# A change to a kernel

A Trainium2 kernel in raw Bass. Each change is traced through the code before it is run; then its result is given, and at the end why.

## The inputs

From the reference program:

~~~python
kernel_name = 'mk_xattn_ffn_d4_seqx_r4_b090d6'
~~~

The reference program's inputs, by name, type and shape:

~~~text
x: float32 [2, 1024, 256]
ctx_1024: float32 [2, 77, 256]
fside_Bx16xSxS2_0: float32 [2, 16, 1024, 77]
mask_Bx1xS2_ik0: int32 [2, 1, 77]
mask_Bx1xSxS2_bf0: bool [2, 1, 1024, 77]
L0_xattn_Wq: float32 [1024, 256]
L0_xattn_bq: float32 [1024]
L0_xattn_Wk: float32 [1024, 256]
L0_xattn_bk: float32 [1024]
L0_xattn_Wv: float32 [1024, 256]
L0_xattn_bv: float32 [1024]
L0_xattn_Wo: float32 [256, 1024]
L0_xattn_bo: float32 [256]
L0_ffn_W_in: float32 [256, 1024]
L0_ffn_b_in: float32 [1024]
L0_ffn_W_out: float32 [1024, 256]
L0_ffn_b_out: float32 [256]
L1_xattn_Wq: float32 [256, 256]
L1_xattn_Wk: float32 [256, 256]
L1_xattn_Wv: float32 [256, 256]
L1_xattn_Wo: float32 [256, 256]
L1_xattn_W1: float32 [1024, 256]
L1_xattn_b1: float32 [1024]
L1_xattn_W2: float32 [256, 1024]
L1_xattn_b2: float32 [256]
L1_xattn_g1: float32 [256]
L1_xattn_be1: float32 [256]
L1_xattn_g2: float32 [256]
L1_xattn_be2: float32 [256]
L1_ffn_ln1_g: float32 [256]
L1_ffn_ln1_b: float32 [256]
L1_ffn_w_qkv: float32 [256, 768]
L1_ffn_b_qkv: float32 [768]
L1_ffn_w_o: float32 [256, 256]
L1_ffn_b_o: float32 [256]
L1_ffn_ln2_g: float32 [256]
L1_ffn_ln2_b: float32 [256]
L1_ffn_gate_w: float32 [256, 8]
L1_ffn_gate_b: float32 [8]
L1_ffn_W1: float32 [8, 256, 1024]
L1_ffn_b1: float32 [8, 1024]
L1_ffn_W2: float32 [8, 1024, 256]
L1_ffn_b2: float32 [8, 256]
L2_ffn_Wg: float32 [256, 8]
L2_ffn_bg: float32 [8]
L2_ffn_W1: float32 [8, 256, 1024]
L2_ffn_b1: float32 [8, 1024]
L2_ffn_W2: float32 [8, 1024, 256]
L2_ffn_b2: float32 [8, 256]
L3_xattn_wq: float32 [256, 256]
L3_xattn_bq: float32 [256]
L3_xattn_wk: float32 [256, 256]
L3_xattn_bk: float32 [256]
L3_xattn_wv: float32 [256, 256]
L3_xattn_bv: float32 [256]
L3_xattn_wo: float32 [256, 256]
L3_xattn_bo: float32 [256]
L3_ffn_Wr: float32 [256, 8]
L3_ffn_br: float32 [8]
L3_ffn_W1: float32 [8, 256, 1024]
L3_ffn_W2: float32 [8, 1024, 256]
~~~

## The kernel

This version passes the check below. Parts that the changes do not touch are left out, as marked.

~~~python
from contextlib import ExitStack, nullcontext
import concourse.bass as bass
from concourse import mybir
ALU = mybir.AluOpType
ACT = mybir.ActivationFunctionType
F32 = mybir.dt.float32
BF16 = mybir.dt.bfloat16
F16 = mybir.dt.float16
I32 = mybir.dt.int32
U8 = mybir.dt.uint8
AX = mybir.AxisListType.X
P = 128
BATCH, SEQ, D = 2, 1024, 256
TOK = BATCH * SEQ
NT = TOK // P
KD = D // P
KEYS = 77
MAIN = 64
REST = KEYS - MAIN
HEADS, DK = 16, 16
FF = 1024
FB = FF // P
EXPERTS = 8
CH = 512
NCH = TOK // CH
ROW = D + EXPERTS
PLACES = (EXPERTS * NT + 2) * P
RING = 4
EPS = 1e-5
NEG = -1e9
SEM_RANGES = (range(130, 178), range(178, 226))
LONG_SEMS = 226
EXPERT_BASE = 98272
ROUND = 12582912.0
class Core:
    def __init__(self, nc, ctx, dram):
        self.nc, self.dram = nc, dram
        sb = lambda name, shape, dt=F32: ctx.enter_context(nc.sbuf_tensor(name, shape, dt))
        self.x = sb("x_resid", [P, NT, D])
        self.rows = sb("x_norm", [P, NT, ROW])
        self.xn = self.rows[:, :, 0:D]
        self.xnT = sb("x_normT", [P, KD, TOK])
        self.ctxT = sb("ctxT_sb", [P, KD, BATCH * KEYS])
        self.ident = sb("ident", [P, P])
        self.stats, self.moments, self.rstd = sb("stats", [P, NT, 6]), sb("moments", [P, NT, 2]), sb("rstd", [P, NT])
        self.half = sb("minus_half", [P, 1])
        self.ps = ctx.enter_context(nc.psum_tensor("banks", [P, 8, CH], F32))
        self.side, self.taken, self.long = 0, 0, LONG_SEMS
        self.arrivals = {}
        self.expert_in = [self.lasting_semaphore(f"expert_in{v}") for v in range(4)]
        self.stream_stored, self.stores = self.lasting_semaphore("stream_stored"), 0
        self.reloaded, self.reloads = [self.lasting_semaphore(f"reloaded{g}") for g in range(NCH)], 0
    def lasting_semaphore(self, name):
        self.long += 1
        return self.nc.alloc_semaphore(name=name, num=self.long - 1)
    def arrival_counter(self, name):
        if name not in self.arrivals:
            self.arrivals[name] = [self.lasting_semaphore(f"{name}_in"), 0]
        return self.arrivals[name]
    def keep_busy(self, pe, bank, times):
        for _ in range(times):
            pe.matmul(self.ps[:, bank, 0:2 * P], self.ident[:], self.ident[:].unsqueeze(1).broadcast_to([P, 2, P]), start=True, stop=True)
    def store_stream(self, sp, stream, g):
        own = slice(4 * g, 4 * g + 4)
        sp.dma_start(stream.rearrange("(t p) d -> p t d", p=P)[:, own], self.x[:, own]).then_inc(self.stream_stored, 16)
        self.stores += 16
    def semaphore(self, ctx, name):
        s = self.nc.alloc_semaphore(name=name, num=SEM_RANGES[self.side][self.taken])
# ... lines 69 to 78 stand in the diff
    nc, dram = core.nc, core.dram
    core.inputs_in = core.lasting_semaphore("inputs_in")
    nc.sync.dma_start(core.x[:], dram["x"].rearrange("b (t p) d -> p (b t) d", p=P)).then_inc(core.inputs_in, 16)
    nc.sync.dma_start(core.ident[:], dram["identity"]).then_inc(core.inputs_in, 16)
    nc.sync.dma_start(core.ctxT[:], dram["ctxT"].rearrange("(k p) n -> p k n", p=P)).then_inc(core.inputs_in, 16)
class Loads:
    def __init__(self, core, ctx, name, counter=None):
        self.core, self.ctx, self.name = core, ctx, name
        self.counter, self.total, self.target = core.arrival_counter(counter or name), 0, None
        self.arrived = self.counter[0]
        self.at = {}
    def place(self, n, shape, dt=F32):
        self.at[n] = self.ctx.enter_context(self.core.nc.sbuf_tensor(f"{self.name}_{n}", shape, dt))
        self.total += 16
    def place_at(self, n, ap):
        self.at[n] = ap
        self.total += 16
    def fetch(self, eng, n, source):
        if self.target is None:
            self.counter[1] += self.total
            self.target = self.counter[1]
        eng.dma_start(self.at[n][:], source).then_inc(self.arrived, 16)
    def wait(self, eng):
        eng.wait_ge(self.arrived, self.target)
    def __getitem__(self, n):
        return self.at[n]
def layer_norm(core, name, src, dst, dstT=None, affineT=None, gain=None, shift=None, first=False, fetch=None, arrivals=None):
    nc = core.nc
    with ExitStack() as ctx:
        sb = lambda n, shape, dt=F32: ctx.enter_context(nc.sbuf_tensor(f"{name}_{n}", shape, dt))
        sem = lambda n: core.semaphore(ctx, f"{name}_{n}")
        stats, moments = sb("stats", [P, NT, 6]), sb("moments", [P, NT, 2])
        std, rstd = sb("std", [P, NT]), sb("rstd", [P, NT])
        stats_done, moments_done, std_done, rstd_done = sem("stats"), sem("moments"), sem("std"), sem("rstd")
        tile_normed, transposed, evacuated, gains_in = sem("normed"), sem("transposed"), sem("evac"), sem("gains")
        affine_done = sem("affine")
        if affineT is not None:
            gT, sT = affineT["gain"], affineT["shift"]
        if gain is not None:
            g_bc, s_bc = sb("gain", [P, D]), sb("shift", [P, D])
        block = core.stage(ctx)
        @block.sync
        def _(sp):
            if fetch is not None:
                fetch(sp)
            if gain is not None:
                sp.dma_start(g_bc[:], bcast(gain, P)).then_inc(gains_in, 16)
                sp.dma_start(s_bc[:], bcast(shift, P)).then_inc(gains_in, 16)
                sp.wait_ge(gains_in, 32)
        def evacuate(eng, is_act, g, k):
            out, in_ = dstT[:, k, g * CH:(g + 1) * CH], core.ps[:, 2 * g + k, :]
            if affineT is not None:
                if is_act:
                    return eng.activation(out, in_, ACT.Identity, bias=sT[:, k:k + 1], scale=gT[:, k:k + 1])
                return eng.tensor_scalar(out, in_, gT[:, k:k + 1], sT[:, k:k + 1], ALU.mult, ALU.add)
            return eng.copy(out, in_) if is_act else eng.tensor_copy(out, in_)
        @block.vector
        def _(dve):
            if first:
                dve.wait_ge(core.inputs_in, 48)
            for t in range(NT):
                if arrivals is not None and t % 4 == 0:
                    dve.wait_ge(arrivals[t // 4], 16 * core.reloads)
                dve.bn_stats(stats[:, t, :], src[:, t, :]).then_inc(stats_done, 1)
            for t in range(NT):
                dve.wait_ge(stats_done, t + 1)
                dve.bn_aggr(moments[:, t, :], stats[:, t, :]).then_inc(moments_done, 1)
            dve.wait_ge(moments_done, NT)
            dve.tensor_scalar(moments[:, :, 1], moments[:, :, 1], EPS, None, ALU.add).then_inc(moments_done, 1)
            dve.wait_ge(std_done, 1)
            dve.reciprocal(rstd[:], std[:]).then_inc(rstd_done, 1)
            dve.wait_ge(rstd_done, 1)
            for t in range(NT):
                dve.tensor_scalar(dst[:, t, :], src[:, t, :], moments[:, t, 0:1], rstd[:, t:t + 1],
                                  ALU.subtract, ALU.mult).then_inc(tile_normed, 1)
            if gain is not None:
                dve.wait_ge(gains_in, 32)
                dve.wait_ge(tile_normed, NT)
                dve.tensor_tensor(dst[:], dst[:], g_bc[:].unsqueeze(1).broadcast_to([P, NT, D]), ALU.mult).then_inc(affine_done, 1)
                dve.wait_ge(affine_done, 1)
# ... lines 159 to 187 left out
def transpose_tokens(core, name, src, dstT):
    nc = core.nc
    with ExitStack() as ctx:
        transposed = core.semaphore(ctx, f"{name}_transposed")
        evacuated = core.semaphore(ctx, f"{name}_evac")
        block = core.stage(ctx)
# ... lines 194 to 211 left out
class RoutingConstants:
    def __init__(self, core, ctx):
        self.core, self.dram, self.loads = core, core.dram, Loads(core, ctx, "route")
        sb = lambda n, shape, dt=F32: ctx.enter_context(core.nc.sbuf_tensor(f"route_{n}", shape, dt))
# ... lines 216 to 219 left out
        self.ones, self.before, self.lanes = sb("ones", [P, P], BF16), sb("before_b", [P, P], BF16), sb("lanes", [P, P], F16)
# ... lines 221 to 223 left out
    def place_passing(self, ctx):
        sb = lambda n, shape: ctx.enter_context(self.core.nc.sbuf_tensor(f"route_{n}", shape, F32))
        self.loads.place_at("before", sb("before", [P, P]))
# ... lines 227 to 242 left out
        pool.tensor_copy(self.before[:], self.loads["before"][:]).then_inc(made, 1)
# ... lines 244 to 253 left out
class RoutedParams:
    def __init__(self, core, ctx, name, counter, gate_w, gate_b, b1=None, b2=None, affine=None):
        self.core, self.name, self.loads = core, name, Loads(core, ctx, f"{name}p", counter)
# ... lines 257 to 265 left out
        if b2 is not None:
            place("b2", [P, EXPERTS * D // P])
            sb = lambda n, shape, dt: ctx.enter_context(core.nc.sbuf_tensor(f"{name}_{n}", shape, dt))
# ... lines 269 to 302 left out
class Experts:
    def __init__(self, core, name, layer, w1, w2):
        self.core, self.name, self.w1_from, self.w2_from, self.base = core, name, w1, w2, 64 * layer
# ... lines 306 to 309 left out
    def keep(self, ctx, until):
        more = until - self.kept
        ctx.enter_context(self.core.nc.sbuf_tensor(f"{self.name}_kept{until}", [P, more, 2, KD * FF], F32, side="right"))
# ... lines 313 to 341 left out
class QuantisedWeights:
    def __init__(self, core, ctx):
        self.dram = core.dram
        sb = lambda n, shape, dt=F32: ctx.enter_context(core.nc.sbuf_tensor(f"qw_{n}", shape, dt))
# ... lines 346 to 359 left out
def query_softmax_attention(core, w, quant, route):
# ... lines 361 to 363 left out
    with ExitStack() as ctx:
        sb = lambda n, shape, dt=F32: ctx.enter_context(nc.sbuf_tensor(f"a0_{n}", shape, dt))
        sem = lambda n: core.semaphore(ctx, f"a0_{n}")
# ... lines 367 to 380 left out
        block = core.stage(ctx)
# ... lines 382 to 513 left out
def quantised_ffn(core, quant, fetch):
    nc, dram, ps = core.nc, core.dram, core.ps
    x, xn, xnT = core.x, core.xn, core.xnT
    with ExitStack() as ctx:
        sb = lambda n, shape, dt=F32: ctx.enter_context(nc.sbuf_tensor(f"q_{n}", shape, dt))
        sem = lambda n: core.semaphore(ctx, f"q_{n}")
# ... lines 520 to 528 left out
        stats_done, moments_done, std_done, rstd_done, tile_normed = sem("stats"), sem("moments"), sem("std"), sem("rstd"), sem("normed")
# ... lines 530 to 534 left out
        block = core.stage(ctx)
# ... lines 536 to 554 left out
        def _(dve):
# ... lines 556 to 590 left out
            dve.reciprocal(rstd[:], std[:]).then_inc(rstd_done, 1)
            dve.wait_ge(rstd_done, 1)
# ... lines 593 to 670 left out
    def __init__(self, core, ctx, name, counter, wqT, wkT, wvT, woT, mask=None, bq=None, bk=None, bv=None, bo=None):
# ... lines 672 to 707 left out
def headed_cross_attention(core, name, w, out, bias=None, arrivals=None, fetch=None, stream=None, experts=None, early=0):
# ... lines 709 to 713 left out
    with ExitStack() as ctx:
        sb = lambda n, shape, dt=F32: ctx.enter_context(nc.sbuf_tensor(f"{name}_{n}", shape, dt))
        sem = lambda n: core.semaphore(ctx, f"{name}_{n}")
# ... lines 717 to 743 left out
        stats_done, moments_done, eps_done, rstd_done, normed, xT_mm, xT_act, xT_dve, biased, v_raw, v_summed, out_stats = (
# ... lines 745 to 748 left out
        block = core.stage(ctx)
# ... lines 750 to 768 left out
        def _(pool):
# ... lines 770 to 775 left out
            if arrivals is not None:
                for g in range(NCH):
# ... lines 778 to 781 left out
                    pool.tensor_tensor(rstd[:, own], rstd[:, own], half[:].broadcast_to([P, 4]), ALU.pow).then_inc(rstd_done, 1)
                pool.wait_ge(rstd_done, NCH)
# ... lines 784 to 830 left out
        def _(dve):
# ... lines 832 to 852 left out
            def normed_tokens(g):
                if arrivals is not None:
                    dve.wait_ge(rstd_done, g + 1)
# ... lines 856 to 1133 left out
def plain_cross_attention(core, inputs, params, stream, experts, early):
    nc, dram, ps = core.nc, core.dram, core.ps
    x, xn, xnT = core.x, core.xn, core.xnT
    with ExitStack() as ctx:
        sb = lambda n, shape, dt=F32: ctx.enter_context(nc.sbuf_tensor(f"a2_{n}", shape, dt))
        sem = lambda n: core.semaphore(ctx, f"a2_{n}")
# ... lines 1140 to 1146 left out
        b2_split, b2_moved, masked, stats_done, moments_done, eps_done, rstd_done, normed, xT_mm, xT_sb = (
            sem(n) for n in ("b2_split", "b2_moved", "masked", "stats", "moments", "eps", "rstd", "normed", "xT_mm", "xT_sb"))
        s_mm, s_ready, max_done, below_done, exp_done, rs_done, pT_mm, pT_sb, y_mm, y_sb, share_sb, joined, out_stats, out_moments = (
            sem(n) for n in ("s_mm", "s_ready", "max", "below", "exp", "rs", "pT_mm", "pT_sb", "y_mm", "y_sb", "share", "joined", "out_stats", "out_moments"))
        block = core.stage(ctx)
        T_BANKS, S_BANK, P_BANK, Y_BANKS = (0, 1), 2, 3, (4, 5, 6, 7)
        @block.sync
        def _(sp):
# ... lines 1155 to 1162 left out
            for g in range(NCH):
                sp.wait_ge(joined, 3 * g + 3)
# ... lines 1165 to 1168 left out
        def _(pool):
            for g in range(NCH):
# ... lines 1171 to 1174 left out
                pool.tensor_tensor(rstd[:, own], rstd[:, own], half[:].broadcast_to([P, 4]), ALU.pow).then_inc(rstd_done, 1)
            params.split_output_bias(pool, b2_split)
            for g in range(NCH):
                for j in range(3):
                    n = 3 * g + j
                    pool.wait_ge(share_sb, n + 1)
                    pool.tensor_tensor(x[:, 4 * g + j, :], x[:, 4 * g + j, :], shares[:, n % 4, :], ALU.add).then_inc(joined, 1)
# ... lines 1182 to 1244 left out
        def _(act):
# ... lines 1246 to 1256 left out
            def weighted(g):
                act.wait_ge(rs_done, g + 1)
                for j in range(3):
                    n, t = 3 * g + j, 4 * g + j
                    act.wait_ge(y_mm, t + 1)
                    if n >= 4:
                        act.wait_ge(joined, n - 3)
# ... lines 1264 to 1282 left out
        def _(dve):
# ... lines 1284 to 1290 left out
            def normed_tokens(g):
                dve.wait_ge(rstd_done, g + 1)
# ... lines 1293 to 1307 left out
            def output_statistics(t):
                if t % 4 == 3:
                    dve.wait_ge(y_sb, t // 4 + 1)
                else:
                    dve.wait_ge(joined, 3 * (t // 4) + t % 4 + 1)
# ... lines 1313 to 1374 left out
def feed_forward_between_norms(core, name, w, after, func):
    nc, ps = core.nc, core.ps
    x, xn, xnT = core.x, core.xn, core.xnT
    with ExitStack() as ctx:
        sb = lambda n, shape, dt=F32: ctx.enter_context(nc.sbuf_tensor(f"{name}_{n}", shape, dt))
        sem = lambda n: core.semaphore(ctx, f"{name}_{n}")
# ... lines 1381 to 1397 left out
        block = core.stage(ctx)
# ... lines 1399 to 1569 left out
                    dve.wait_ge(n_stats, c + 1)
                    dve.bn_aggr(moments3[:, c, :], stats3[:, c, :]).then_inc(n_moments, 1)
                if has(b):
                    dve.wait_ge(x_stats, b + 1)
                    dve.bn_aggr(moments2[:, b, :], stats2[:, b, :]).then_inc(x_moments, 1)
                if has(d):
                    dve.wait_ge(n_rstd, d + 1)
                    if d >= 4:
                        dve.wait_ge(left_mm, d - 3)
                    dve.tensor_scalar(leaving[:, d % 4, :], xn[:, d, :], moments3[:, d, 0:1], rstd3[:, d:d + 1],
                                      ALU.subtract, ALU.mult).then_inc(left, 1)
def routed_layer(core, name, kind, src, stream, func, params, route, experts, fetched, ready, last=False):
    nc, dram, ps = core.nc, core.dram, core.ps
    x, xn, xnT = core.x, core.xn, core.xnT
    table = dram["scratch_rows"][0:TOK + 1, :]
    local = kind == "threshold"
    G = {"top2": 2, "threshold": EXPERTS, "top1": 1}[kind]
    S = min(G * NT + EXPERTS, EXPERTS * NT)
    W = NT if local else S
    COLS = G * W if local else W
    with ExitStack() as ctx:
        sb = lambda n, shape, dt=F32: ctx.enter_context(nc.sbuf_tensor(f"{name}_{n}", shape, dt))
        sem = lambda n: core.semaphore(ctx, f"{name}_{n}")
        experts.keep(ctx, EXPERTS)
        slot_of = lambda e: e * -1 + (EXPERTS - 1)
        biased, affine = params.b1_from is not None, params.affine is not None
        b1_sb = params["b1"] if biased else None
        wg_sb, bg_sb, wide_gate = params["wg"], params["bg"], sb("wide_gate", [P, KD, 32])
        rank, counting, earlier = route.rank, route.counting, route.earlier
        if affine:
            g_sb, s_sb = params["gain"], params["shift"]
        moments, rstd, half = core.moments, core.rstd, core.half
        ones_b, before_b, lanes_b, tokens = route.ones, route.before, route.lanes, route.tokens
        tiles_b = route.marked_tiles[:] if local else route.tiles[:, 0:W]
        if not local:
            m1, m2, r1, e2 = (sb(n, [P, NT]) for n in ("m1", "m2", "r1", "e2"))
        chosen = sb("chosen", [P, NT + 1, EXPERTS], BF16)
        tiles_of, start, ends = sb("tiles_of", [P, EXPERTS]), sb("start", [P, EXPERTS]), sb("ends", [P, EXPERTS])
        tile_at, lane_at = sb("tile_at", [P, G, NT], F16), sb("lane_at", [P, G, NT], F16)
        ids = sb("ids", [P, COLS + 4], I32)
        ends_of, room_of = sb("ends_of", [P, 1]), sb("room_of", [P, 1])
        lf = sb("lf", [1, 1])
        expert, column, last_pair_sb = sb("expert", [1, S + 2], I32), sb("column", [1, S + 4], I32), sb("last_pair", [1, 1], I32)
        rows, rowsT = sb("rows", [P, RING, ROW]), sb("rowsT", [P, 2, KD, P])
        hT, y = sb("hT", [P, 2, FB, P]), sb("y", [P, RING, D])
        weight, row_ids, bias = sb("weight", [P, RING]), sb("row_ids", [P, 2 * RING], I32), sb("bias", [P, 2, FB])
        opened, warm = sb("opened", [P, 1]), sb("warm", [P, 1])
        early = rows[:].rearrange("p v d -> p (v d)")
        lg, picks, slot = (early[:, a * NT * EXPERTS:b * NT * EXPERTS] for a, b in ((0, 1), (1, 3), (3, 4)))
        lg, slot = (v.rearrange("p (t e) -> p t e", e=EXPERTS) for v in (lg, slot))
        picks = picks.rearrange("p (g t e) -> p g t e", g=2, e=EXPERTS)
        t1, t2 = picks[:, 0], picks[:, 1]
        place, quot, by_mask = (early[:, a:a + n] for a, n in ((512, G * NT), (640, G * NT), (768, EXPERTS * EXPERTS)))
        place, quot = (v.rearrange("p (g t) -> p g t", t=NT) for v in (place, quot))
        by_mask = by_mask.rearrange("p (a b) -> p a b", a=EXPERTS)
        by_expert = early[:, 912:912 + EXPERTS]
        turned = rowsT[:].rearrange("p u k n -> p (u k n)")
        reached = turned[0:EXPERTS - 1, 0:S + 2]
        w8 = core.rows[:, :, D:D + EXPERTS]
        halfs = lambda v: v.bitcast(F16)
        lane_hits = halfs(xnT[:, 0, :]).rearrange("p (u n t) -> p u n t", u=2, t=NT)
        lanes_wide = halfs(xnT[:, 1, 0:P * NT // 2]).rearrange("p (n t) -> p n t", t=NT)
        tiles_wide = halfs(xnT[:, 1, P * NT // 2:(P + W) * NT // 2]).rearrange("p (w t) -> p w t", t=NT)
        tile_hits = halfs(y[:].rearrange("p v d -> p (v d)"))[:, 0:G * NT * W].rearrange("p (g w t) -> p g w t", g=G, t=NT)
        tokens_at = halfs(hT[:].rearrange("p u f n -> p (u f n)"))[:, 0:G * NT * W].rearrange("p (g w t) -> p g w t", g=G, t=NT)
        w1_tile = xnT[:].rearrange("p u (k f) -> p u k f", k=KD)
        eps_done, rstd_done, tile_normed, gate_wide = sem("eps"), sem("rstd"), sem("normed"), sem("gate_wide")
        transposed, evac_act, evac_dve = sem("transposed"), sem("evac_act"), sem("evac_dve")
        stored, made, x_in = sem("stored"), sem("made"), core.reloaded
        logits_sb, logits_mm, wide, ends_known, pairs_done, where_mm, where_done = (
            sem(n) for n in ("logits_sb", "logits_mm", "wide", "ends_known", "pairs", "where_mm", "where"))
        core.reloads += not last
        experts_ready = sem("experts_ready")
        g_mm, chain, act_in, act_out, w_done, chosen_done, rank_mm = (
            sem("g_mm"), sem("chain"), sem("act_in"), sem("act_out"), sem("w"), sem("chosen"), sem("rank_mm"))
        parts_done, lanes_done, table_mm, ids_done = sem("parts"), sem("lanes"), sem("table_mm"), sem("ids")
        ids_in, ids_seen, tail_in, y_free, y_taken, acc_in = (
            sem("ids_in"), sem("ids_seen"), sem("tail"), sem("y_free"), sem("y_taken"), sem("acc_in"))
        row_free = sem("row_free")
        rT_mm, rT_sb, h_mm, hT_sb, y_mm, y_sb, w1_in = (
# ... lines 1650 to 1656 stand in the diff
        turns_before = lambda g, own: sum(((c, k) in DVE_TURNS) == own for c in range(g + 1) for k in range(KD))
        STORED = 16 * (NCH + 1)
        PAIRS = 4
        def each_pair(eng, last_pair, step, finish=None):
            with eng.Fori(0, S // 2 // PAIRS) as g:
                with eng.If(g * PAIRS <= last_pair):
                    for q in range(PAIRS):
                        step(g * PAIRS + q, q)
                    if finish is not None:
                        with eng.If(last_pair < g * PAIRS + PAIRS):
                            finish()
        def each_tile(eng, step):
            last_pair = eng.value_load(last_pair_sb[:], min_val=0, max_val=S // 2 - 1)
            def pair(i, q):
                with eng.If(i <= last_pair):
                    for u in range(2):
                        step(i * 2 + u, u, 2 * q + u, i, last_pair)
            each_pair(eng, last_pair, pair)
            return last_pair
        @block.sync
        def _(sp):
            def arrived(e):
                experts.landed(sp, e)
                sp.sem_inc(experts_ready, 1)
            for g in range(NCH):
                sp.wait_ge(tile_normed, 4 * g + 4)
                sp.dma_start(table[g * CH:(g + 1) * CH, 0:D].rearrange("(t p) d -> p t d", p=P), xn[:, 4 * g:4 * g + 4]).then_inc(stored, 16)
            for e in range(fetched):
                arrived(e)
            for v in range(2):
                sp.wait_ge(rows_in[v], 16)
            for e in range(fetched, fetched + 2):
                experts.fetch(sp, e)
            for e in range(fetched, EXPERTS):
                arrived(e)
                if e + 2 < EXPERTS:
                    experts.fetch(sp, e + 2)
            sp.wait_ge(acc_in, 1)
            if not last:
                for g in range(NCH):
                    own = slice(4 * g, 4 * g + 4)
                    sp.dma_start(x[:, own], stream.rearrange("(t p) d -> p t d", p=P)[:, own]).then_inc(x_in[g], 16)
        @block.gpsimd
        def _(pool):
            for g in range(ready, NCH):
                own = slice(4 * g, 4 * g + 4)
                pool.tensor_scalar(rstd[:, own], moments[:, own, 1], EPS, None, ALU.add).then_inc(eps_done, 1)
                pool.wait_ge(eps_done, g - ready + 1)
                pool.tensor_tensor(rstd[:, own], rstd[:, own], half[:].broadcast_to([P, 4]), ALU.pow).then_inc(rstd_done, 1)
            pool.memset(wide_gate[:], 0.0).then_inc(gate_wide, 1)
            pool.wait_ge(gate_wide, 1)
            params.wait(pool)
            pool.tensor_copy(wide_gate[:, :, 0:EXPERTS], wg_sb[:]).then_inc(gate_wide, 1)
            pool.memset(chosen[:, NT, :], 0.0).then_inc(made, 1)
            pool.tensor_copy(ids[:, COLS:COLS + 3], route.pad_id[:].broadcast_to([P, 3])).then_inc(made, 1)
            pool.dma_start(opened[:], dram["lane"]).then_inc(y_out, 16)
            pool.wait_ge(ends_known, 1)
            pool.tensor_scalar(lf[:], ends[0:1, EXPERTS - 1:EXPERTS], 0.5, -0.75, ALU.mult, ALU.add).then_inc(pairs_done, 1)
            pool.wait_ge(pairs_done, 1)
            pool.tensor_scalar(lf[:], lf[:], ROUND, ROUND, ALU.add, ALU.subtract).then_inc(pairs_done, 1)
            pool.wait_ge(pairs_done, 2)
            pool.tensor_scalar(lf[:], lf[:], 0.0, None, ALU.max).then_inc(pairs_done, 1)
            pool.wait_ge(pairs_done, 3)
            pool.tensor_copy(last_pair_sb[:], lf[:]).then_inc(pairs_done, 1)
            def gather(s, w):
                if local:
                    at = pool.value_load(column[0:1, bass.ds(s, 1)], min_val=0, max_val=COLS + 1)
                else:
                    at = s
                pool.tensor_copy(row_ids[:, w:w + 1], ids[:, bass.ds(at, 1)]).then_inc(ids_in, 1)
                pool.wait_ge(ids_in, s + 1)
                pool.sem_inc(ids_seen, 1)
                pool.indirect_dma_start(rows[:, w % RING, :], None, table, bass.IndirectOffsetOnAxis(ap=row_ids[:, w:w + 1], axis=0),
                                        bounds_check=TOK, oob_is_err=False).then_inc(rows_in[w % RING], 16)
            def add_rows(s, u, w, i, last_pair):
                with pool.If(i + 1 < last_pair):
                    pool.wait_ge(tail_in, s + 3)
                    pool.sem_inc(row_free, 1)
                    gather(s + RING, (w + RING) % (2 * RING))
                pool.wait_ge(y_out, s * 16 + 16)
# ... lines 1737 to 1859 left out
        def _(dve):
# ... lines 1861 to 1873 left out
            for t in range(NT):
                if t >= 4 * ready and t % 4 == 0:
                    dve.wait_ge(rstd_done, t // 4 - ready + 1)
# ... lines 1877 to 2077 left out
def self_attention(core, w, acc, params, stream, experts, early):
# ... lines 2079 to 2081 left out
    with ExitStack() as ctx:
        sb = lambda n, shape, dt=F32: ctx.enter_context(nc.sbuf_tensor(f"sa_{n}", shape, dt))
        sem = lambda n: core.semaphore(ctx, f"sa_{n}")
# ... lines 2085 to 2089 left out
        with ExitStack() as c2:
            sb2 = lambda n, shape, dt=F32: c2.enter_context(nc.sbuf_tensor(f"sp_{n}", shape, dt))
# ... lines 2092 to 2105 left out
            block = core.stage(c2)
# ... lines 2107 to 2246 left out
        with ExitStack() as c3:
            sb3 = lambda n, shape, dt=F32: c3.enter_context(nc.sbuf_tensor(f"sh_{n}", shape, dt))
# ... lines 2249 to 2263 left out
            block = core.stage(c3)
# ... lines 2265 to 2428 left out
                        if s + 2 < NP:
                            rises(s + 2, n % (2 * KT))
                        act.wait_ge(b_mm, n + 1)
                        if n >= 4:
                            act.wait_ge(pv_mm, n // 2 - 1)
                        act.activation(pT[:, n % 4, :, :], ps[:, B_BANK + 2 * (n % 2):B_BANK + 2 * (n % 2) + 2, :], ACT.Exp,
                                       scale=DK ** -0.5).then_inc(exp_done, 1)
                    act.wait_ge(pv_mm, (s + 1) * KT)
                    if s:
                        act.wait_ge(on_mm, s)
                    act.copy(oT_sb_[:], ps[:, O_BANK, :]).then_inc(oT_done, 1)
            @block.vector
            def _(dve):
                count = [0]
                def link(ins):
                    count[0] += 1
                    ins.then_inc(chain, 1)
                    dve.wait_ge(chain, count[0])
                def reduce_scores(s, chunks):
                    for c in chunks:
                        n = s * NA + c
                        h, t, half = c // (2 * KT), c // 2 % KT, c % 2
                        col = h * KT + t
                        if c // 2 not in RISING[s]:
                            dve.wait_ge(a_mm, n + 1)
                            dve.tensor_reduce(mhalf[:, s % 2, half, col:col + 1], ps[:, bank["a", s, c], :], AX, ALU.max).then_inc(a_max, 1)
                        elif half:
                            dve.wait_ge(a_mm, n + 1)
                            dve.wait_ge(a_rise, rise_count[n])
                            more = rise[:, (rise_count[n] - 1) % 4, :]
                            dve.tensor_tensor_reduce(more, ps[:, bank["a", s, c], :], more, 1.0, -3e38, ALU.add, ALU.max, mhalf[:, s % 2, 0, col:col + 1]).then_inc(a_max, 1)
                def join_maxima(s):
                    dve.wait_ge(a_max, max_count[(s + 1) * NA])
                    dve.tensor_tensor(m32[:], mhalf[:, s % 2, 0, :], mhalf[:, s % 2, 1, :], ALU.max).then_inc(m_split, 1)
                def maxima_rows(s):
                    dve.wait_ge(mT_mm, s + 1)
                    if s:
                        dve.wait_ge(max_out, 16 * s)
                    top = ps[0:2 * KT, bank["m", s, 0], 0:P]
                    link(dve.tensor_scalar(mT[:, 0, :], top, -1.0, None, ALU.mult))
                    link(dve.scalar_tensor_tensor(mrest[:], top, -1.0, mT[:, 0, :], ALU.mult, ALU.subtract))
                    link(dve.tensor_copy(mT[:, 1, :], mrest[:]))
                    dve.tensor_tensor(mT[:, 2, :], mrest[:], mT[:, 1, :], ALU.subtract).then_inc(mT_sb, 1)
                def finish(s):
                    b, hp = s // (HEADS // 2), s % (HEADS // 2)
                    dve.wait_ge(on_mm, s + 1)
                    if s:
                        dve.wait_ge(on_done, s)
                    o = ps[:, bank["o", s, 0], :].rearrange("p (j g d) -> p j g d", g=4, d=32)
                    link(dve.reciprocal(rs[:], o[:, :, :, DK]))
                    for h in range(2):
                        dst = on[:, b * KT:(b + 1) * KT, (2 * hp + h) * DK:(2 * hp + h + 1) * DK].rearrange("p (g j) d -> p j g d", g=2)
                        ins = dve.tensor_tensor(dst, o[:, :, 2 * h:2 * h + 2, 0:DK],
                                                rs[:, :, 2 * h:2 * h + 2].unsqueeze(3).broadcast_to([P, 4, 2, DK]), ALU.mult)
                    ins.then_inc(on_done, 1)
                link(dve.memset(mhalf[:], -3e38))
                reduce_scores(0, range(NA))
                join_maxima(0)
                reduce_scores(1, range(0, 4))
                maxima_rows(0)
                reduce_scores(1, range(4, NA))
                join_maxima(1)
                for s in range(NP):
                    if s + 2 < NP:
                        reduce_scores(s + 2, range(0, 8))
                    if s + 1 < NP:
                        maxima_rows(s + 1)
                    if s + 2 < NP:
                        reduce_scores(s + 2, range(8, 12))
                    if s:
                        finish(s - 1)
                    if s + 2 < NP:
                        reduce_scores(s + 2, range(12, NA))
                        join_maxima(s + 2)
                finish(NP - 1)
        transpose_tokens(core, "sat", on, core.xnT)
        token_projection(core, "sao", w["wo"], acc, stream)
def token_projection(core, name, w, acc, stream):
    nc, ps = core.nc, core.ps
    with ExitStack() as ctx:
# ... lines 2509 to 2515 stand in the diff
                sp.wait_ge(joined, 4 * g + 4)
                core.store_stream(sp, stream, g)
        @block.tensor
        def _(pe):
            for t in range(NT):
                if t >= 4:
                    pe.wait_ge(y_sb, t - 3)
                for k in range(KD):
                    mm = pe.matmul(ps[:, t % 4, 0:D], core.xnT[:, k, t * P:(t + 1) * P], w[:, k, :], start=(k == 0), stop=(k == KD - 1))
                mm.then_inc(y_mm, 1)
            core.keep_busy(pe, 7, 3)
        @block.vector
        def _(dve):
            def add_projection(t):
                dve.wait_ge(y_mm, t + 1)
                dve.tensor_tensor(acc[:, t, :], acc[:, t, :], ps[:, t % 4, 0:D], ALU.add).then_inc(y_sb, 1)
            def statistics(t):
                dve.wait_ge(y_sb, t + 1)
                dve.bn_stats(stats[:, t, :], acc[:, t, :]).then_inc(stats_done, 1)
            def output_moments(t):
                dve.wait_ge(stats_done, t + 1)
                dve.bn_aggr(moments[:, t, :], stats[:, t, :]).then_inc(moments_done, 1)
            add_projection(0)
            for t in range(1, NT):
                add_projection(t)
                statistics(t - 1)
                if t >= 2:
                    output_moments(t - 2)
            statistics(NT - 1)
            output_moments(NT - 2)
            output_moments(NT - 1)
        @block.gpsimd
        def _(pool):
            def reciprocals(g):
                own = slice(4 * g, 4 * g + 4)
                pool.wait_ge(moments_done, 4 * g + 4)
                pool.tensor_scalar(rstd[:, own], moments[:, own, 1], EPS, None, ALU.add).then_inc(eps_done, 1)
                pool.wait_ge(eps_done, g + 1)
                pool.tensor_tensor(rstd[:, own], rstd[:, own], half[:].broadcast_to([P, 4]), ALU.pow).then_inc(rstd_done, 1)
            for t in range(NT):
                pool.wait_ge(y_sb, t + 1)
# ... lines 2557 to 2562 stand in the diff
        x, xn, xnT = core.x, core.xn, core.xnT
        load_inputs(core)
        route = RoutingConstants(core, ctx)
        first_routed = ExitStack()
        first_params = RoutedParams(core, first_routed, "m1", "q", dram["L1f_gate_w"], dram["L1f_gate_b"], dram["L1f_b1"], dram["L1f_b2"],
                                    (dram["L1f_ln2_g"], dram["L1f_ln2_b"]))
        with ExitStack() as to_self:
            projections = ProjectionWeights(core, to_self)
            with ExitStack() as to_feed_forward:
                feed_forward = FeedForwardWeights(core, to_feed_forward)
                with ExitStack() as to_headed:
                    headed = HeadedWeights(core, to_headed, "a1", "a0k", *(dram[f"L1_W{n}T"] for n in "qkvo"))
                    with ExitStack() as layer:
                        quant = QuantisedWeights(core, layer)
                        with ExitStack() as attention:
                            weights = QueryAttentionWeights(core, attention)
                            route.place_passing(attention)
                            def fetch_layer(sp):
                                weights.fetch(sp)
                                quant.fetch(sp)
                                route.fetch(sp)
                            layer_norm(core, "n0", x, xn, xnT, first=True, fetch=fetch_layer)
                            query_softmax_attention(core, weights, quant, route)
                        quantised_ffn(core, quant, headed.fetch)
                    def fetch_next(sp):
                        feed_forward.fetch(sp)
                        projections.fetch(sp)
                    headed_cross_attention(core, "a1", headed, xn, bias=dram["bias"], fetch=fetch_next)
                feed_forward_between_norms(core, "f1", feed_forward, projections, ACT.Gelu)
            experts = Experts(core, "m1", 0, dram["L1f_W1"], dram["L1f_W2"])
            experts.keep(first_routed, 2)
            self_attention(core, projections, xn, first_params, dram["scratch_acc"], experts, 2)
        with first_routed:
            routed_layer(core, "m1", "top2", xn, dram["scratch_acc"], ACT.Relu, first_params, route, experts, 2, ready=2)
        with ExitStack() as routed:
            params = RoutedParams(core, routed, "m2", "a0k", dram["L2_Wg"], dram["L2_bg"], dram["L2_b1"], dram["L2_b2"])
            experts = Experts(core, "m2", 1, dram["L2_W1"], dram["L2_W2"])
            experts.keep(routed, 3)
            with ExitStack() as layer:
                inputs = PlainAttentionInputs(core, layer)
                plain_cross_attention(core, inputs, params, dram["scratch_acc"], experts, 3)
            routed_layer(core, "m2", "threshold", x, dram["scratch_acc"], ACT.Relu, params, route, experts, 3, ready=0)
        with ExitStack() as routed:
            params = RoutedParams(core, routed, "m3", "q", dram["L3_Wr"], dram["L3_br"])
            experts = Experts(core, "m3", 2, dram["L3_W1"], dram["L3_W2"])
            experts.keep(routed, 3)
            with ExitStack() as layer:
                headed = HeadedWeights(core, layer, "a3", "a0o", *(dram[f"L3_w{n}"] for n in "qkvo"), mask=dram["mask_bf"],
                                       bq=dram["L3_bq"], bk=dram["L3_bk"], bv=dram["L3_bv"], bo=dram["L3_bo"])
                headed.fetch(nc.sync)
                headed_cross_attention(core, "a3", headed, x, arrivals=core.reloaded, fetch=params.fetch,
                                       stream=dram["out"].rearrange("b s d -> (b s) d"), experts=experts, early=3)
            routed_layer(core, "m3", "top1", x, dram["out"].rearrange("b s d -> (b s) d"), ACT.Gelu, params, route,
                         experts, 3, ready=3, last=True)
def laid_out(inputs):
    import numpy as np
    g = lambda n: np.asarray(inputs[n])
    t = lambda n: np.ascontiguousarray(np.swapaxes(np.asarray(inputs[n]), -1, -2))
    a = {}
    a["x"] = g("x")
    a["ctx"] = g("ctx_1024")
    a["ctxT"] = np.ascontiguousarray(g("ctx_1024").reshape(BATCH * KEYS, D).T)
    a["bias"] = np.ascontiguousarray(g("fside_Bx16xSxS2_0").reshape(BATCH, HEADS, SEQ // P, P, KEYS).transpose(0, 2, 3, 1, 4)
                                     .reshape(NT, P, HEADS, KEYS))
    a["mask_ik"] = g("mask_Bx1xS2_ik0").reshape(BATCH, KEYS)
    a["mask_bf"] = g("mask_Bx1xSxS2_bf0").reshape(TOK, KEYS)
    for n in ("Wk", "Wv", "Wo"):
        a[f"L0_{n}T"] = t(f"L0_xattn_{n}")
    a["L0_Wq"] = g("L0_xattn_Wq")
    for n in ("bq", "bk", "bv", "bo"):
        a[f"L0_{n}"] = g(f"L0_xattn_{n}")
    a["L0_WinT"], a["L0_Wout"] = t("L0_ffn_W_in"), g("L0_ffn_W_out")
    a["L0_bin"], a["L0_bout"] = g("L0_ffn_b_in"), g("L0_ffn_b_out")
    for n in ("Wq", "Wk", "Wv", "Wo"):
        a[f"L1_{n}T"] = t(f"L1_xattn_{n}")
    a["L1_W1T"], a["L1_W2T"] = t("L1_xattn_W1"), t("L1_xattn_W2")
    a["L1_b1"] = g("L1_xattn_b1")
    for n in ("b2", "g1", "be1", "g2", "be2"):
        a[f"L1_{n}"] = g(f"L1_xattn_{n}")
    for n in ("ln1_g", "ln1_b", "ln2_g", "ln2_b", "gate_w", "gate_b", "W1", "b1", "W2", "b2"):
# ... lines 2643 to 2687 left out
~~~

## The check

Each version is built for the chip and then run in the instruction-level simulator with its race detector on. The run must end, and the outputs must be finite and agree with the reference within bounds. A version can fail by a data race, a semaphore race, a deadlock, NaN or inf, wrong values, a read of memory that it has not written, or a refusal by the build. The simulator fills memory that was never written with NaN and refuses most reads of bytes that still belong to an earlier tile. The race detector takes semaphore waits and drains, with what follows from them, as order. Queue order serves between TensorE's matmuls and transposes, except in the row-tile case below; on another engine it does not order a compute instruction's write after an earlier compute instruction's read, whatever the distance. It also counts as data races, when nothing orders them, two engines on one PSUM bank and 32-partition quadrant, reads included; two matmuls from different row tiles of one tiling mode into one bank and quadrant; and two Pool instructions in which different Q7 cores both read or both write the same 16 partitions, the cores being counted from each operand's start partition. A wait on an engine's compute instruction covers its earlier compute instructions. Most reads of SBUF or PSUM bytes last written under another tensor's name are refused, padding included.

## Change 1, to the kernel above

~~~diff
--- before.py
+++ after.py
@@ -69,10 +69,10 @@
         ctx.callback(self.nc.release_semaphore, s)
         self.taken += 1
         return s
-    def stage(self, ctx):
+    def stage(self, ctx, gpsimd_done=False):
         self.side, self.taken = 1 - self.side, 0
         self.nc.gpsimd.sem_clear(SEM_RANGES[self.side])
-        return ctx.enter_context(self.nc.Block())
+        return ctx.enter_context(self.nc.Block(no_gpsimd_drain=gpsimd_done))
 def bcast(ap, n):
     return ap.unsqueeze(0).broadcast_to([n] + list(ap.shape))
 def load_inputs(core):
@@ -1650,7 +1650,7 @@
             sem(n) for n in ("rT_mm", "rT_sb", "h_mm", "hT_sb", "y_mm", "y_sb", "w1_in"))
         y_out = core.lasting_semaphore(f"{name}_y_out")
         rows_in = [core.lasting_semaphore(f"{name}_rows_in{v}") for v in range(RING)]
-        block = core.stage(ctx)
+        block = core.stage(ctx, gpsimd_done=True)
         R_BANK, H_BANK, Y_BANK, RANK_BANK, TABLE_BANK = (0, 7), (1, 3), (5, 6), 5, 6
         GATE_BANK, TURNED_BANK, WHERE_BANK, SPARE_BANK, COLUMN_AT = 0, 2, 7, 4, CH // 2
         DVE_TURNS = ((2, 1), (3, 1))
@@ -2509,7 +2509,7 @@
         stats, moments, rstd, half = core.stats, core.moments, core.rstd, core.half
         y_mm, y_sb, joined, stats_done, moments_done, eps_done, rstd_done = (
             core.semaphore(ctx, f"{name}_{n}") for n in ("y_mm", "y_sb", "joined", "stats", "moments", "eps", "rstd"))
-        block = core.stage(ctx)
+        block = core.stage(ctx, gpsimd_done=True)
         @block.sync
         def _(sp):
             for g in range(NCH):
@@ -2557,6 +2557,8 @@
                 pool.tensor_tensor(core.x[:, t, :], core.x[:, t, :], acc[:, t, :], ALU.add).then_inc(joined, 1)
                 if t in (6, 10):
                     reciprocals(t // 4 - 1)
+            pool.wait_ge(joined, NT)
+            pool.wait_ge(rstd_done, 2)
 def program(nc, dram):
     with ExitStack() as ctx:
         core = Core(nc, ctx, dram)
~~~

### Trace

1. The diff, hunk by hunk.
- `stage` gains `gpsimd_done=False`, passed as `no_gpsimd_drain` to `Block`; `sem_clear(SEM_RANGES[self.side])` stays ahead of it.
- `routed_layer` passes True. This stage runs three times (m1, m2, m3).
- `token_projection` passes True. It runs once, as "sao", just before m1.
- The Pool body of `token_projection` gains `pool.wait_ge(joined, NT)` and `pool.wait_ge(rstd_done, 2)`. No buffer, bank, shape or index changes.

2. Which semaphores a clear touches. A stage allocates from `SEM_RANGES[self.side]`, then `stage` flips the side and clears the other range. That range served the previous block and serves the next one. For an unflagged stage the argument stays False. After a flagged block, the first Pool instruction of the next stage clears the flagged block's semaphores. Question: can a Pool increment of the flagged block still be in flight then?

3. `token_projection`, Pool engine instructions. For t = 0..15 each add does `.then_inc(joined, 1)`, giving 16 in all. `if t in (6, 10)` calls `reciprocals(0)` and `reciprocals(1)`. Each increments `eps_done` once and waits for it (1, then 2), then increments `rstd_done`, ending at 2. The new waits ask for joined 16 and rstd_done 2, exactly the totals, so they neither hang nor leave a remainder. The last `eps_done` wait is 2 of 2. All three of Pool's semaphores are closed before it leaves the body.

4. Could the new waits block another engine? At t = 10, `reciprocals(1)` waits for `moments_done` 8, produced by DVE, which waits only on `y_mm`, `y_sb` and `stats_done`. None of these waits on Pool. SP waits for joined 4, 8, 12, 16, each reached. No cycle appears.

5. Memory handed on from "sao". Pool writes `core.x` and `rstd` groups 0 and 1. The next stage is m1 with `ready=2`: Pool computes groups 2 and 3 from moments written by DVE, and DVE reads rstd groups 0 and 1 without a wait. The wait for rstd_done 2 puts Pool's arrival at the end of the block behind those rstd writes. The stores of x are on SP with `stream_stored`, a lasting semaphore; the Pool drain never concerned them.

6. `routed_layer`, early Pool part. The rstd loop, `wide_gate`, `chosen`, `ids` columns and `lf` are engine instructions counted on eps_done, rstd_done, gate_wide, made and pairs_done. In the printed lines, for `made` and the fourth `pairs_done` no wait stands directly behind them on Pool. Question: are they open at the end? Later `gather` issues `pool.tensor_copy(row_ids...)` and then `pool.wait_ge(ids_in, s + 1)`. A wait on an engine's compute instruction covers its earlier compute instructions, so every earlier Pool compute instruction is closed with the first gather. The last gather closes with the same line.

7. Gather DMAs. `rows_in` is lasting, so the clear does not touch it. Each row tile must be landed before it is used by the rest of the pipeline. A mid-trip issues s + 4 only under `i + 1 < last_pair`, so no gather runs beyond the last pair. With top1, 2048 tokens make at least 16 tiles, so the first four slots are always used. The consumer's waits are in omitted lines.

8. Scatter DMAs. `pool.wait_ge(y_out, s * 16 + 16)`: s = 0 waits for `opened`; s = 1 waits for the first scatter; the last s waits for the one before it. Who waits for the last scatter? SP has `sp.wait_ge(acc_in, 1)` and then reloads x from `stream`, which would be stale unless acc_in follows the last y_out. The line raising acc_in is left out. SP waits on it even with `last=True`, so a Block end cannot precede it. The Trainium skill's DMA page ties landed data to a DMA's full completion count.

9. Sequencer-only increments: `sem_inc(ids_seen)`, `sem_inc(row_free)`. The PSUM page warns that a sequencer increment says nothing of engine work in flight. Here each printed one follows a wait: ids_seen follows ids_in, and row_free follows tail_in. Such increments precede Pool's leaving the block in its own sequencer's order, so the later clear follows them.

10. The clear before a flagged block must be seen before the block after it uses that range. Pool performs the clear, then a whole block body with waits, then meets the others at the end. Pool's later arrival covers the clear. The other engines' exits from the block do not change in the printed lines.

11. Reuse of SBUF after m1: `rows`, `row_ids`, `y` are freed and new parameters are loaded there. Pool's `row_ids` copies are closed by ids_in; the scatter's read of `y` is closed by whatever precedes acc_in.

12. Weighing. No printed line leaves a Pool instruction or increment unclosed. The riskiest access is the m1 read of rstd and the clear of joined and rstd_done right after "sao"; `pool.wait_ge(joined, NT)` and `pool.wait_ge(rstd_done, 2)` close them. The remaining risk is the unseen tail of Pool's body in `routed_layer`, where a late increment would give a semaphore race. The forecast is a pass.

Verdict before the run: it passes the check (chance of passing: 81 in 100).

### Result

The version passed the check. It also gave the right result on a Trainium2 chip.

## Why change 1 passed

A near version failed with a semaphore race:

~~~text
SemaphoreRace: Pool (I-575) clears semaphore 193:a0_route_made from 12 to 0 but is not ordered after these increments of it, which may then land after it:
  Pool (I-239) (incremented it to 12)
~~~

From that version to this one:

~~~diff
--- before.py
+++ after.py
@@ -70,8 +70,8 @@
         self.taken += 1
         return s
-    def stage(self, ctx):
+    def stage(self, ctx, gpsimd_done=False):
         self.side, self.taken = 1 - self.side, 0
         self.nc.gpsimd.sem_clear(SEM_RANGES[self.side])
-        return ctx.enter_context(self.nc.Block(no_gpsimd_drain=True))
+        return ctx.enter_context(self.nc.Block(no_gpsimd_drain=gpsimd_done))
 def bcast(ap, n):
     return ap.unsqueeze(0).broadcast_to([n] + list(ap.shape))
@@ -1651,5 +1651,5 @@
         y_out = core.lasting_semaphore(f"{name}_y_out")
         rows_in = [core.lasting_semaphore(f"{name}_rows_in{v}") for v in range(RING)]
-        block = core.stage(ctx)
+        block = core.stage(ctx, gpsimd_done=True)
         R_BANK, H_BANK, Y_BANK, RANK_BANK, TABLE_BANK = (0, 7), (1, 3), (5, 6), 5, 6
         GATE_BANK, TURNED_BANK, WHERE_BANK, SPARE_BANK, COLUMN_AT = 0, 2, 7, 4, CH // 2
@@ -2510,5 +2510,5 @@
         y_mm, y_sb, joined, stats_done, moments_done, eps_done, rstd_done = (
             core.semaphore(ctx, f"{name}_{n}") for n in ("y_mm", "y_sb", "joined", "stats", "moments", "eps", "rstd"))
-        block = core.stage(ctx)
+        block = core.stage(ctx, gpsimd_done=True)
         @block.sync
         def _(sp):
@@ -2558,4 +2558,6 @@
                 if t in (6, 10):
                     reciprocals(t // 4 - 1)
+            pool.wait_ge(joined, NT)
+            pool.wait_ge(rstd_done, 2)
 def program(nc, dram):
     with ExitStack() as ctx:
~~~

The omitted drain matters where a stage's semaphores are reused. The block after a stage clears that stage's range through `self.nc.gpsimd.sem_clear(SEM_RANGES[self.side])`, and the clear is on Pool. A Pool increment still in flight may land after it.

The near version passed `no_gpsimd_drain=True` to every `Block`. Its message shows Pool (I-575) clearing `a0_route_made` from 12, not ordered after the increment to 12 by Pool (I-239). The checker's rule, taken from the message, is that queue order on Pool does not put the clear behind the increment.

In this version `no_gpsimd_drain=gpsimd_done` with default False restores the drain there. Only two kinds of stage opt out. In `token_projection`, `pool.wait_ge(joined, NT)` asks for 16 of 16 increments and covers Pool's earlier instructions. `pool.wait_ge(rstd_done, 2)` names the two reciprocals. SP also waits for `joined` 16, so whether the block would pass without the new waits is not run.

In `routed_layer` each call of `gather` does `pool.wait_ge(ids_in, s + 1)`, which covers the earlier `made` and `pairs_done` increments. The end of Pool's body is not printed. The GPSIMD skill page says a Pool instruction's completion gates only what waits on its semaphore, which fits the message.

The trace in hindsight. The forecast was right. Steps 2 and 3 decided it: step 2 asked whether an increment may be in flight at the next clear, and step 3 counted `joined` to 16 and `rstd_done` to 2 and matched both to the new waits. Step 6 closed `made` and the fourth `pairs_done` through the `ids_in` wait. Steps 7, 8 and 11 rested on left-out lines, as did the end of Pool's `routed_layer` body named in step 12. The pass settles for the simulator that no late Pool increment there meets the clear. The chip run gave the right result but does not prove order.

To carry over. When a block's Pool drain is dropped and the next stage clears its semaphores from Pool, check that each of Pool's DMA increments has been waited for, and each of its compute increments or a later Pool compute instruction, before the block ends. Make the omission per block, since one stage with an unwaited last compute increment breaks it.
